# An early square-root activation at the head of the scalar engine's stream, with a small scratch tensor and the wait on the epsilon constant moved up to it

A Trainium2 kernel in raw Bass, reviewed for correctness before it was run.

## The reference

~~~python
import numpy as np
import jax
import jax.numpy as jnp
def _softmax(x, axis=-1):
    return jax.nn.softmax(x, axis=axis)
def _gelu(x):
    return jax.nn.gelu(x, approximate=True)
def _silu(x):
    return jax.nn.silu(x)
def _sigmoid(x):
    return jax.nn.sigmoid(x)
def _layernorm(x, axis=-1, eps=1e-05):
    m = jnp.mean(x, axis=axis, keepdims=True)
    v = jnp.var(x, axis=axis, keepdims=True)
    return (x - m) / jnp.sqrt(v + eps)
def _scatter_add(tgt, idx, src, axis=0):
    return tgt.at[idx].add(src)
def _segment_sum(src, seg, n):
    return jax.ops.segment_sum(src, seg, n)
kernel_name = 'mk_decoder_preln_d1_seqx_r4_daf4ae'
def setup_inputs(seed: int=0):
    np.random.seed(seed)
    _w = jnp.asarray
    def _rec_inputs():
        import jax
        import jax.numpy as jnp
        _rk = jax.random.key(seed)
        x = -0.000125 + 0.9999 * jax.random.normal(jax.random.fold_in(_rk, 1), (2, 512, 1024), jnp.float32)
        _lenS = 512 - jax.random.randint(jax.random.fold_in(_rk, 7), (2,), 0, max(1, 512 // 4) + 1, jnp.int32)
        _lenS2 = 1024 - jax.random.randint(jax.random.fold_in(_rk, 8), (2,), 0, max(1, 1024 // 4) + 1, jnp.int32)
        _ctx_4096P = jax.random.normal(jax.random.fold_in(_rk, 11), (2, 16, 1024), jnp.float32)
        _ctx_4096c = jax.random.dirichlet(jax.random.fold_in(_rk, 511), 0.3 * jnp.ones((16,), jnp.float32), (2, 1024))
        _ctx_4096t = jnp.einsum('bsk,bkd->bsd', _ctx_4096c, _ctx_4096P)
        _ctx_4096t = _ctx_4096t * jax.lax.rsqrt(jnp.mean(jnp.square(_ctx_4096t)) + 1e-12) * 0.953939
        ctx_4096 = -5.72187e-05 + 0.999849 * (_ctx_4096t + 0.3 * jax.random.normal(jax.random.fold_in(_rk, 611), (2, 1024, 1024), jnp.float32))
        return (x, ctx_4096)
    x, ctx_4096 = _rec_inputs()
    def _L0_attn_setup():
        import jax, jax.numpy as jnp
        import numpy as np
        H = 1024
        D = H // 4
        key = jax.random.key(seed)
        k1, k2, k3, k4, k5 = jax.random.split(key, 5)
        x = jax.random.normal(k1, (4, 1024, H), dtype=jnp.float32)
        s_in = 1.0 / np.sqrt(H)
        Wqkv = jax.random.normal(k2, (H, 3 * D), dtype=jnp.float32) * s_in
        bqkv = jax.random.normal(k3, (3 * D,), dtype=jnp.float32) * 0.01
        Wo = jax.random.normal(k4, (D, H), dtype=jnp.float32) * (1.0 / np.sqrt(D))
        bo = jax.random.normal(k5, (H,), dtype=jnp.float32) * 0.01
        return {'x': x, 'Wqkv': Wqkv, 'bqkv': bqkv, 'Wo': Wo, 'bo': bo}
    _L0_attn_all = _L0_attn_setup()
    _L0_attn_in = {k: v for k, v in _L0_attn_all.items() if k in ('Wqkv', 'bqkv', 'Wo', 'bo')}
    del _L0_attn_all
    def _L0_xattn_setup():
        import jax, jax.numpy as jnp
        import numpy as np
        QMIN = 0.0
        QMAX = 255.0
        def fake_quant(x, scale, zp):
            s = scale.reshape(())
            z = zp.reshape(())
            q = jnp.clip(jnp.round(x / s + z), QMIN, QMAX)
            return (q - z) * s
        key = jax.random.key(seed)
        k1, k2 = jax.random.split(key)
        B, M, K, N = (4, 512, 1024, 1024)
        x1 = jax.random.normal(k1, (B, M, K), dtype=jnp.float32)
        x2 = jax.random.normal(k2, (B, K, N), dtype=jnp.float32)
        x1_scale = jnp.full((1,), 8.0 / 255.0, dtype=jnp.float32)
        x1_zp = jnp.full((1,), 128.0, dtype=jnp.float32)
        x2_scale = jnp.full((1,), 8.0 / 255.0, dtype=jnp.float32)
        x2_zp = jnp.full((1,), 128.0, dtype=jnp.float32)
        return {'x1': x1, 'x2': x2, 'x1_scale': x1_scale, 'x1_zp': x1_zp, 'x2_scale': x2_scale, 'x2_zp': x2_zp}
    _L0_xattn_all = _L0_xattn_setup()
    _L0_xattn_in = {k: v for k, v in _L0_xattn_all.items() if k in ('x1_scale', 'x1_zp', 'x2_scale', 'x2_zp')}
    del _L0_xattn_all
    def _L0_ffn_setup():
        import jax, jax.numpy as jnp
        import numpy as np
        DIM = 1024
        INTER = 3584
        SPARSITY = 64
        RANK = 16
        key = jax.random.key(seed)
        ks = jax.random.split(key, 5)
        B, T = (64, 1)
        x = jax.random.normal(ks[0], (B, T, DIM), dtype=jnp.float32)
        c1_w = jax.random.normal(ks[1], (RANK, DIM), dtype=jnp.float32) * (1.0 / np.sqrt(DIM))
        c2_w = jax.random.normal(ks[2], (INTER, RANK), dtype=jnp.float32) * (1.0 / np.sqrt(RANK))
        w1 = jax.random.normal(ks[3], (INTER, DIM), dtype=jnp.float32) * (1.0 / np.sqrt(DIM))
        w2t = jax.random.normal(ks[4], (INTER, DIM), dtype=jnp.float32) * (1.0 / np.sqrt(INTER))
        return {'x': x, 'c1_w': c1_w, 'c2_w': c2_w, 'w1': w1, 'w2t': w2t}
    _L0_ffn_all = _L0_ffn_setup()
    _L0_ffn_in = {k: v for k, v in _L0_ffn_all.items() if k in ('c1_w', 'c2_w', 'w1', 'w2t')}
    del _L0_ffn_all
    return {'x': x, 'ctx_4096': ctx_4096, 'L0_attn_Wqkv': _L0_attn_in['Wqkv'], 'L0_attn_bqkv': _L0_attn_in['bqkv'], 'L0_attn_Wo': _L0_attn_in['Wo'], 'L0_attn_bo': _L0_attn_in['bo'], 'L0_xattn_x1_scale': _L0_xattn_in['x1_scale'], 'L0_xattn_x1_zp': _L0_xattn_in['x1_zp'], 'L0_xattn_x2_scale': _L0_xattn_in['x2_scale'], 'L0_xattn_x2_zp': _L0_xattn_in['x2_zp'], 'L0_ffn_c1_w': _L0_ffn_in['c1_w'], 'L0_ffn_c2_w': _L0_ffn_in['c2_w'], 'L0_ffn_w1': _L0_ffn_in['w1'], 'L0_ffn_w2t': _L0_ffn_in['w2t']}
def reference(x, ctx_4096, L0_attn_Wqkv, L0_attn_bqkv, L0_attn_Wo, L0_attn_bo, L0_xattn_x1_scale, L0_xattn_x1_zp, L0_xattn_x2_scale, L0_xattn_x2_zp, L0_ffn_c1_w, L0_ffn_c2_w, L0_ffn_w1, L0_ffn_w2t):
    import jax
    import jax.numpy as jnp
    def _L0_attn_ref(x, Wqkv, bqkv, Wo, bo):
        import jax, jax.numpy as jnp
        import numpy as np
        H = 1024
        D = H // 4
        B, S, C = x.shape
        d = C // 4
        qkv = jnp.einsum('bsc,cf->bsf', x, Wqkv) + bqkv
        qkv = qkv.reshape(B, S, 3, d)
        q, k, v = (qkv[:, :, 0], qkv[:, :, 1], qkv[:, :, 2])
        scale = 1.0 / jnp.sqrt(jnp.float32(d)).astype(x.dtype)
        attn = jnp.einsum('bqd,bkd->bqk', q, k) * scale
        attn = jax.nn.softmax(attn, axis=-1)
        out = jnp.einsum('bqk,bkd->bqd', attn, v)
        return jnp.einsum('bqd,dc->bqc', out, Wo) + bo
    def _L0_xattn_ref(x1, x2, x1_scale, x1_zp, x2_scale, x2_zp):
        import jax, jax.numpy as jnp
        import numpy as np
        QMIN = 0.0
        QMAX = 255.0
        def fake_quant(x, scale, zp):
            s = scale.reshape(())
            z = zp.reshape(())
            q = jnp.clip(jnp.round(x / s + z), QMIN, QMAX)
            return (q - z) * s
        q1 = fake_quant(x1, x1_scale, x1_zp)
        q2 = fake_quant(x2, x2_scale, x2_zp)
        return jnp.matmul(q1, q2)
    def _L0_ffn_ref(x, c1_w, c2_w, w1, w2t):
        import jax, jax.numpy as jnp
        import numpy as np
        DIM = 1024
        INTER = 3584
        SPARSITY = 64
        RANK = 16
        B, T, M = x.shape
        xf = x.reshape(B * T, M)
        inter = xf @ c1_w.T @ c2_w.T
        n_blocks = INTER // SPARSITY
        blk = inter.reshape(B * T, n_blocks, SPARSITY)
        idx = jnp.argmax(blk, axis=-1) + jnp.arange(0, INTER, SPARSITY)
        w1_g = w1[idx]
        w2_g = w2t[idx]
        h = jax.nn.relu(jnp.einsum('bkm,bm->bk', w1_g, xf))
        out = jnp.einsum('bk,bkm->bm', h, w2_g)
        return out.reshape(B, T, M)
    x = x + _L0_attn_ref(_layernorm(x, axis=-1), L0_attn_Wqkv, L0_attn_bqkv, L0_attn_Wo, L0_attn_bo)
    x = x + _L0_xattn_ref(_layernorm(x, axis=-1), ctx_4096, L0_xattn_x1_scale, L0_xattn_x1_zp, L0_xattn_x2_scale, L0_xattn_x2_zp)
    x = x + _L0_ffn_ref(_layernorm(x, axis=-1), L0_ffn_c1_w, L0_ffn_c2_w, L0_ffn_w1, L0_ffn_w2t)
    return x
_drawn_inputs = setup_inputs
def setup_inputs(seed=0):
    import zlib
    import numpy as np
    out = dict(_drawn_inputs(seed))
    spreads = {}
    factors = {'L0_attn_bqkv': 3.873,
     'L0_attn_bo': 4.13,
     'L0_ffn_c1_w': 8.0,
     'L0_ffn_c2_w': 8.0,
     'L0_ffn_w1': 8.0,
     'L0_ffn_w2t': 8.0}
    for name, (base, spread) in spreads.items():
        noise = np.random.default_rng([zlib.crc32(name.encode()), seed]).standard_normal(out[name].shape)
        drawn = base * np.exp(spread * noise) if base else spread * noise
        out[name] = jnp.asarray(drawn.astype(out[name].dtype))
    for name, factor in factors.items():
        out[name] = (out[name] * factor).astype(out[name].dtype)
    return out
~~~

## The kernel before

This version passed the check below.

Parts that the change does not touch are left out, as marked.

~~~python
from contextlib import ExitStack
import concourse.bass as bass
from concourse import mybir
P = 128
F32 = mybir.dt.float32
F32R = mybir.dt.float32r
BF16 = mybir.dt.bfloat16
ALU = mybir.AluOpType
ACT = mybir.ActivationFunctionType
AX = mybir.AxisListType
KB = 1024
BANK = 512
U1_BANK = 5
RING = 6
EPS = 1e-5
ROUND = 12582912.0
QMAX = 255.0
CENTRE = 128.0
def job_order():
    both = lambda kind, a: [(kind, a, 0), (kind, a, 1)]
    jobs = both("T1", 0) + both("T1", 1) + both("T1", 2) + [("V", 0, 0)] + both("T1", 3) + [("V", 0, 1)]
    jobs += [("Q", 0, 0), ("Q", 0, 1)] + both("T1", 4) + [("Q", 0, 2)] + both("T1", 5)
    jobs += [("Q", 0, 3)] + both("T1", 6) + both("T1", 7)
    jobs += [("S", 0, i) for i in range(4)]
    jobs += [("Q", 1, c) for c in range(4)] + both("V", 1)
    jobs += [("PT", 0, i) for i in range(4)] + [("S", 1, i) for i in range(4)] + both("O", 0)
    jobs += [("PT", 1, i) for i in range(4)]
    for t in range(4):
        jobs += both("WO", t)
    jobs += both("O", 1) + both("CB", 0)
    for t in range(4, 8):
        jobs += both("WO", t)
    jobs += both("CB", 1)
    for t in range(7):
        jobs += both("XA", t)
    jobs += both("T3", 0) + both("T3", 1) + both("XA", 7)
    for t in range(2, 6):
        jobs += both("T3", t)
    jobs += [("U", 0)] + both("T3", 6) + both("T3", 7)
    return jobs
JOBS = job_order()
NJ = len(JOBS)
HIDDEN_0 = [(0, 0), (1, 0), (0, 1), (1, 1), (2, 0), (3, 0), (2, 1), (3, 1)]
HIDDEN = [(0, 0), (0, 1), (1, 0), (1, 1), (2, 0), (3, 0), (2, 1), (3, 1)]
CHAINS = [(0, 0, 2), (0, 2, 2), (0, 4, 4), (1, 0, 4), (1, 4, 2), (1, 6, 2), (2, 0, 4), (2, 4, 2), (2, 6, 2)]
W_ORDER = (2, 0, 1)
HI_KINDS = ("T1", "Q", "V", "PT", "O", "T3")
def nth(*job):
    return JOBS.index(job)
def last_in(b):
    return max(n for n in range(NJ) if n % RING == b)
def nth_hi(*job):
    return sum(j[0] in HI_KINDS for j in JOBS[:nth(*job)])
def nth_chain(rnd, t):
    return next(n for n, (r, first, count) in enumerate(CHAINS) if r == rnd and first <= t < first + count)
def decoder_layer(nc, x_in, ctx_in, wqkv, bqk, bv, wo, bo, s1, z1, s2, z2, c1, c2, w1, w2, out):
    D = x_in.shape[2]
    NT = x_in.shape[0]
    NB = 2
    TB = NT // NB
    KD = D // P
    HD = wqkv.shape[3]
    DC = HD // P
    RANK = c1.shape[2]
    SLOTS = P // RANK
    BLK = 64
    NG = c2.shape[0]
    GH = c2.shape[2]
    GJ = GH // P
    SB = TB * P
    SCALE = 1.0 / 16.0
    assert (D, NT, HD, GH, SB, HD ** 0.5) == (1024, 8, 256, BANK, BANK, 1 / SCALE)
    base = (nc.sbuf_base + 31) // 32 * 32
    def at(name, kb, shape, dt):
        t = nc.alloc_sbuf_tensor_at(name, shape, dt, offset=base + int(kb * KB))
        size = 2 if dt == BF16 else 4
        for d in shape[1:]:
            size *= d
        assert base + int(kb * KB) + size <= nc.sbuf_usable_end, name
        return t
    x = at("x", 0, [P, NT, D], F32)
    xT_hi = [at(f"xT_hi{b}", 32 + 32 * b, [P, KD, SB], F32R) for b in range(NB)]
    xT_lo = [at(f"xT_lo{b}", 48 + 32 * b, [P, KD, SB], F32R) for b in range(NB)]
    W_hi = at("W_hi", 96, [P, 3, KD, HD], F32R)
    W_lo = at("W_lo", 120, [P, 3, KD, HD], F32R)
    W_raw = at("W_raw", 168, [P, 3, KD, HD], F32)
    q_hi, q_lo, k_hi, k_lo, v_hi, v_lo = (
        [at(f"{n}{b}", 144 + 24 * b + 4 * i, [P, TB, HD] if n[0] == "v" else [P, DC, SB], F32R) for b in range(NB)]
        for i, n in enumerate(("q_hi", "q_lo", "k_hi", "k_lo", "v_hi", "v_lo")))
    xn = at("xn", 192, [P, 2, D], F32)
    ctx_raw = at("ctx_raw", 48, [P, 2, D], F32)
    ctx_slot = [ctx_raw[:, 0, :], ctx_raw[:, 1, :], xn[:, 0, :], xn[:, 1, :]]
    probs = at("probs", 56, [P, TB, SB], F32)
    q2 = [at("q2_0", 32, [P, KD, D], BF16), at("q2_1", 96, [P, KD, D], BF16)]
    pT_hi = at("pT_hi", 64, [P, TB, SB], F32R)
    pT_lo = at("pT_lo", 72, [P, TB, SB], F32R)
    oT_hi = at("oT_hi", 80, [P, DC, SB], F32R)
    oT_lo = at("oT_lo", 84, [P, DC, SB], F32R)
    Wo_raw = at("Wo_raw", 88, [P, DC, D], F32)
    Wo_hi = at("Wo_hi", 112, [P, DC, D], F32R)
    Wo_lo = at("Wo_lo", 120, [P, DC, D], F32R)
    pairs = at("pairs", 136, [P, KD // 2, D], BF16)
    q2_sum = at("q2_sum", 88, [P, NB, D], F32R)
    ones_r = at("ones_r", 204, [P, P], F32R)
    corr = at("corr", 128, [P, NB, D], F32)
    q1 = at("q1", 136, [P, 4, D], BF16)
    q1T = at("q1T", 160, [P, 2, KD, P], BF16)
    xn3 = [at(f"xn3_{i}", kb, [P, D], F32) for i, kb in enumerate((112, 116, 184, 188))]
    c1_raw = at("c1_raw", 120, [P, KD, RANK], F32)
    c1_cut = at("c1_cut", 121, [P, KD, SLOTS, RANK], F32R)
    u_hi = at("u_hi", 125, [P, SB], F32)
    u_lo = at("u_lo", 203, [P, SB], F32)
    h_hi = at("h_hi", 96, [P, GJ, NT * P], F32R)
    h_lo = at("h_lo", 112, [P, GJ, NT * P], F32R)
    w2_lo = at("w2_lo", 128, [P, GJ, D], F32R)
    w1_hi = at("w1_hi", 144, [P, 2, KD, P], F32R)
    w1_lo = at("w1_lo", 152, [P, 2, KD, P], F32R)
    w2_hi = at("w2_hi", 160, [P, GJ, D], F32R)
    w_raw = at("w_raw", 176, [P, 2, D], F32)
    maskT = at("maskT", 184, [P, GJ, NT * P], BF16)
    u_stack = at("u_stack", 192, [P, NT * P], F32R)
    c2_raw = at("c2_raw", 196, [P, GH], F32)
    c2_stack = at("c2_stack", 198, [P, GH], F32R)
    cand = at("cand", 200, [P, GH], BF16)
    pick = at("pick", 201, [P, GH], BF16)
    order = at("order", 202, [P, GH], BF16)
    bo_b = at("bo_b", 200, [P, D], F32)
    bv_b = at("bv_b", 204, [P, HD], F32)
    smalls = [205.0]
    def small(name, shape, dt):
        t = at(name, smalls[0], shape, dt)
        size = 2 if dt == BF16 else 4
        for d in shape[1:]:
            size *= d
        smalls[0] += (size + 31) // 32 * 32 / KB
        return t
    id_f = small("id_f", [P, P], F32)
    id_b = small("id_b", [P, P], BF16)
    bqk_s = small("bqk_s", [P, 2 * DC], F32)
    uncentre = small("uncentre", [P, 1], F32)
    stats = small("stats", [P, NT, 12], F32)
    mv = small("mv", [P, NT, 2], F32)
    eps = small("eps", [P, 1], F32)
    sdev = small("sdev", [P, NT], F32)
    rinv = small("rinv", [P, NT], F32)
    newt = small("newt", [P, NT], F32)
    rstd = small("rstd", [P, NT], F32)
    nmr = small("nmr", [P, NT], F32)
    qp = small("qp", [P, 4], F32)
    qd = small("qd", [P, 8], F32)
    inv1, inv2, s12, d1, d2, cs, rb_mul, rb_add = (qd[:, i:i + 1] for i in range(8))
    smax = small("smax", [P, NT], F32)
    nbias = small("nbias", [P, NT], F32)
    qmul = small("qmul", [P, NT], F32)
    qadd = small("qadd", [P, NT], F32)
    psum_row = small("psum_row", [P, NT], F32)
    q1_sum = small("q1_sum", [P, NT], F32)
    pinv = small("pinv", [P, NT], F32)
    rowbias = small("rowbias", [P, NT], F32)
    mslot = small("mslot", [P, 2], F32)
    bmax = small("bmax", [P, GH // BLK], F32)
    cmax = small("cmax", [P, GH // BLK], BF16)
    with ExitStack() as ctx:
        bank = [ctx.enter_context(nc.psum_tensor(f"bank{i}", [P, BANK], F32)) for i in range(8)]
        score_bank = bank[6]
        u_bank = [bank[nth("U", 0) % RING], bank[U1_BANK]]
        q1T_bank = bank[7][:, :].bitcast(BF16)
        maskT_bank = bank[7][:, 0:BANK // 2].bitcast(BF16)
        def sem(name):
            return ctx.enter_context(nc.semaphore(name))
        x_loaded = [sem(f"x_loaded{t}") for t in range(NT)]
        W_loaded = [[sem(f"W_loaded{i}_{h}") for h in range(2)] for i in range(3)]
        bias_loaded = sem("bias_loaded")
        qp_loaded = sem("qp_loaded")
        ctx_loaded = [sem(f"ctx_loaded{i}") for i in range(4)]
        Wo_loaded = sem("Wo_loaded")
        c1_loaded = sem("c1_loaded")
        c2_loaded = sem("c2_loaded")
        w_loaded = [sem(f"w_loaded{i}") for i in range(2)]
        stored = sem("stored")
        ident_zeroed = sem("ident_zeroed")
        ident_ready = sem("ident_ready")
        id_b_ready = sem("id_b_ready")
        order_ready = sem("order_ready")
        qp_ready = sem("qp_ready")
        mm_done = sem("mm_done")
        hi_done = sem("hi_done")
        bank_free = sem("bank_free")
        vec = sem("vec")
        mv_done = sem("mv_done")
        eps_ready = sem("eps_ready")
        sdev_ready = sem("sdev_ready")
        rstd_ready = sem("rstd_ready")
        normed = sem("normed")
        vbias_added = sem("vbias_added")
        W_hi_done = sem("W_hi_done")
        W_lo_done = sem("W_lo_done")
        bo_added = sem("bo_added")
        nbias_ready = sem("nbias_ready")
        exp_done = sem("exp_done")
        Wo_hi_done = sem("Wo_hi_done")
        Wo_lo_done = sem("Wo_lo_done")
        ctx_scaled = sem("ctx_scaled")
        ctx_rounded = sem("ctx_rounded")
        q2_done = sem("q2_done")
        q1_rounded = sem("q1_rounded")
        q1_done = sem("q1_done")
        q1T_done = sem("q1T_done")
        q1T_copied = sem("q1T_copied")
        uncentre_ready = sem("uncentre_ready")
        ones_r_ready = sem("ones_r_ready")
        pairs_added = sem("pairs_added")
        summing = sem("summing")
        q2_summed = sem("q2_summed")
        rowbias_ready = sem("rowbias_ready")
        corr_added = sem("corr_added")
        c1_done = sem("c1_done")
        u1_done = sem("u1_done")
        u_stacked = sem("u_stacked")
        w_hi_done = sem("w_hi_done")
        w_lo_done = sem("w_lo_done")
        c2_done = sem("c2_done")
        score_done = sem("score_done")
        score_read = sem("score_read")
        pick_ready = sem("pick_ready")
        maskT_done = sem("maskT_done")
        maskT_copied = sem("maskT_copied")
        relu_masked = sem("relu_masked")
        h_hi_done = sem("h_hi_done")
        def job_bank(*job):
            return bank[nth(*job) % RING]
        PER = 2 * GJ + 2 * NT
        WSEQ = [("w1", 0), ("w1", 1), ("w2", 0), ("w2", 1), ("w1", 2), ("w2", 2), ("w1", 3), ("w2", 3)]
        NW = len(WSEQ)
        UNIT_BANK = [(0, 1, 4, 5, 2, 3)[u % 6] for u in range(2 * NT)]
        def hidden_nth(g, j, half):
            return g * PER + (NJ + hidden_pos(g, j, half))
        def unit_nth(g, u):
            return g * PER + (NJ + 2 * GJ + u)
        def hidden_pos(g, j, half):
            return (HIDDEN_0 if isinstance(g, int) and g == 0 else HIDDEN).index((j, half))
        def prev_unit_on(b):
            return max(u for u in range(2 * NT) if UNIT_BANK[u] == b)
        block = ctx.enter_context(nc.Block())
        @block.sync
        def _(sp):
            def load_x(*tiles):
                for t in tiles:
                    sp.dma_start(x[:, t, :], x_in[t]).then_inc(x_loaded[t], 16)
            def load_W(i):
                for h in range(2):
                    k = slice(h * KD // 2, (h + 1) * KD // 2)
                    sp.dma_start(W_raw[:, i, k, :], wqkv[i][:, k, :]).then_inc(W_loaded[i][h], 16)
            load_x(0, 1)
            load_W(W_ORDER[0])
            load_x(2, 3)
            for dst, src in ((bqk_s[:, :], bqk), (bv_b[:, :], bv.partition_broadcast(P)),
                             (bo_b[:, :], bo.partition_broadcast(P))):
                sp.dma_start(dst, src).then_inc(bias_loaded, 16)
            load_W(W_ORDER[1])
            load_x(4, 5)
            load_W(W_ORDER[2])
            load_x(6, 7)
            for i, src in enumerate((s1, z1, s2, z2)):
                sp.dma_start(qp[:, i:i + 1], src.partition_broadcast(P)).then_inc(qp_loaded, 16)
            sp.wait_ge(mm_done, nth("T1", 7, 1) + 1)
            for i in range(NB * KD):
                if i >= 4:
                    sp.wait_ge(q2_done, i - 3)
                sp.dma_start(ctx_slot[i % 4], ctx_in[i]).then_inc(ctx_loaded[i % 4], 16)
            def load_w(which, j, g, slot):
                src = w1 if which == "w1" else w2
                sp.dma_start(w_raw[:, slot, :], src[g * GJ + j]).then_inc(w_loaded[slot], 16)
            def load_c2(g):
                for i in range(SLOTS):
                    sp.dma_start(c2_raw[RANK * i:RANK * (i + 1), :], c2[g]).then_inc(c2_loaded, 16)
            sp.wait_ge(mm_done, nth("O", 1, 1) + 1)
            load_w(*WSEQ[0], 0, 0)
            load_w(*WSEQ[1], 0, 1)
            sp.wait_ge(mm_done, nth("WO", 7, 1) + 1)
            sp.dma_start(c1_raw[:, :, :], c1).then_inc(c1_loaded, 16)
            sp.wait_ge(q1_done, NT)
            load_c2(0)
            def group(g, last):
                if not last:
                    sp.wait_ge(c2_done, g + 1)
                    load_c2(g + 1)
                for i in range(NW - 2 if last else NW):
                    sp.wait_ge(w_lo_done, g * NW + (i + 1))
                    which, j = WSEQ[(i + 2) % NW]
                    load_w(which, j, g + 1 if i + 2 >= NW else g, i % 2)
            with sp.Fori(0, NG - 1) as g:
                group(g, False)
            group(NG - 1, True)
            for t in range(NT - 1):
                sp.wait_ge(bank_free, unit_nth(NG - 1, 2 * t + 1) + 1)
                sp.dma_start(out[t], x[:, t, :]).then_inc(stored, 16)
            for n in range(2):
                c = slice(n * BANK, (n + 1) * BANK)
                sp.wait_ge(bank_free, unit_nth(NG - 1, 2 * (NT - 1) + n) + 1)
                sp.dma_start(out[NT - 1][:, c], x[:, NT - 1, c]).then_inc(stored, 16)
            sp.wait_ge(stored, 16 * (NT + 1))
        @block.gpsimd
        def _(pool):
            nc.gpsimd.memset(id_f[:, :], 0.0).then_inc(ident_zeroed, 1)
            pool.wait_ge(ident_zeroed, 1)
            nc.gpsimd.affine_select(out=id_f[:, :], in_=id_f[:, :], compare_op=ALU.not_equal, fill=1.0,
                                    base=0, pattern=[[-1, P]], channel_multiplier=1).then_inc(ident_ready, 1)
            for n, i in enumerate(W_ORDER):
                for h in range(2):
                    pool.wait_ge(W_hi_done, 2 * n + h + 1)
                    k = slice(h * KD // 2, (h + 1) * KD // 2)
                    nc.gpsimd.tensor_tensor(W_lo[:, i, k, :], W_raw[:, i, k, :], W_hi[:, i, k, :].bitcast(F32),
                                            ALU.subtract).then_inc(W_lo_done, 1)
            pool.wait_ge(bias_loaded, 48)
            for t in range(NT):
                pool.wait_ge(normed, t + 1)
                nc.gpsimd.tensor_tensor(x[:, t, :], x[:, t, :], bo_b[:, :], ALU.add).then_inc(bo_added, 1)
            SUMS = (KD // 2 - 2) + (KD - 2)
            def sum_q2(b):
                s = q2_sum[:, b, :]
                if b == 0:
                    pool.wait_ge(pairs_added, 1)
                    tiles = [pairs[:, i, :] for i in range(KD // 2)]
                else:
                    pool.wait_ge(q2_done, 2 * KD)
                    tiles = [q2[b][:, i, :] for i in range(KD)]
                add = tiles[0]
                for i in range(1, len(tiles)):
                    if i == len(tiles) - 1:
                        nc.gpsimd.tensor_tensor(s, add, tiles[i], ALU.add).then_inc(q2_summed, 1)
                    else:
                        nc.gpsimd.tensor_tensor(s, add, tiles[i], ALU.add).then_inc(summing, 1)
                        pool.wait_ge(summing, i + (KD // 2 - 2 if b else 0))
                        add = s.bitcast(F32)
            for i in range(NB * KD):
                pool.wait_ge(ctx_rounded, i + 1)
                if i == KD:
                    pool.wait_ge(mm_done, nth("Q", 1, 3) + 1)
                nc.gpsimd.tensor_scalar(q2[i // KD][:, i % KD, :], ctx_slot[i % 4], -(ROUND + CENTRE), 1.0,
                                        ALU.add, ALU.mult).then_inc(q2_done, 1)
                if i == NB * KD - 3:
                    sum_q2(0)
            sum_q2(1)
            def add_corr(t):
                pool.wait_ge(normed, NT + t + 1)
                pool.wait_ge(rowbias_ready, t + 1)
                pool.wait_ge(bank_free, nth("CB", t // TB, 1) + 1)
                nc.gpsimd.tensor_tensor(x[:, t, :], x[:, t, :], corr[:, t // TB, :], ALU.add).then_inc(summing, 1)
                pool.wait_ge(summing, SUMS + t + 1)
                nc.gpsimd.tensor_scalar(x[:, t, :], x[:, t, :], rowbias[:, t:t + 1], 1.0, ALU.add,
                                        ALU.mult).then_inc(corr_added, 1)
            for t in range(NT):
                add_corr(t)
            nc.gpsimd.iota(order[:, :].rearrange("p (b w) -> p b w", w=BLK), pattern=[[0, GH // BLK], [-1, BLK]],
                           base=BLK, channel_multiplier=0,
                           allow_small_or_imprecise_dtypes=True).then_inc(order_ready, 1)
            def cut_w(g, i):
                which, j = WSEQ[i % NW]
                pool.wait_ge(w_hi_done, g * NW + (i + 1))
                hi, lo = (w1_hi[:, j % 2], w1_lo[:, j % 2]) if which == "w1" else (w2_hi[:, j], w2_lo[:, j])
                raw = w_raw[:, i % 2, :]
                if which == "w1":
                    raw = raw.rearrange("p (k m) -> p k m", k=KD)
                nc.gpsimd.tensor_tensor(lo, raw, hi.bitcast(F32), ALU.subtract).then_inc(w_lo_done, 1)
            cut_w(0, 0)
            cut_w(0, 1)
            for i in range(2, NW):
                cut_w(0, i)
            with pool.Fori(1, NG) as g:
                for i in range(NW):
                    cut_w(g, i)
        @block.scalar
        def _(act):
            def roots(rnd, t):
                n = nth_chain(rnd, t)
                s = slice(t, t + CHAINS[n][2])
                if n == 0:
                    act.wait_ge(eps_ready, 1)
                act.wait_ge(mv_done, rnd * NT + s.stop)
                nc.scalar.activation(sdev[:, s], mv[:, s, 1], ACT.Sqrt, bias=eps[:, 0:1],
                                     scale=1.0).then_inc(sdev_ready, 1)
            def norm(rnd, t):
                act.wait_ge(rstd_ready, nth_chain(rnd, t) + 1)
                if rnd == 0 and t >= 2:
                    act.wait_ge(mm_done, nth("T1", t - 2, 1) + 1)
                if rnd == 1 and t < 2:
                    act.wait_ge(q2_done, 2 * KD - 1 + t)
                if rnd == 1 and t >= 2:
                    act.wait_ge(q1_done, t - 1)
                if rnd == 2 and t >= 4:
                    act.wait_ge(mm_done, nth("T3", t - 4, 1) + 1)
                dst = xn3[t % 4][:, :] if rnd == 2 else xn[:, t % 2, :]
                mul, add = (qmul, qadd) if rnd == 1 else (rstd, nmr)
                func = ACT.Relu if rnd == 1 else ACT.Identity
                nc.scalar.activation(dst, x[:, t, :], func, bias=add[:, t:t + 1],
                                     scale=mul[:, t:t + 1]).then_inc(normed, 1)
            def hi_T(rnd, t, h):
                job = ("T1" if rnd == 0 else "T3", t, h)
                act.wait_ge(mm_done, nth(*job) + 1)
                nc.scalar.activation(
                    xT_hi[t // TB][:, 4 * h:4 * h + 4, (t % TB) * P:(t % TB + 1) * P],
                    job_bank(*job)[:, :].rearrange("p (k m) -> p k m", k=4), ACT.Copy).then_inc(hi_done, 1)
            def hi_W(i, h):
                act.wait_ge(W_loaded[i][h], 16)
                k = slice(h * KD // 2, (h + 1) * KD // 2)
                nc.scalar.activation(W_hi[:, i, k, :], W_raw[:, i, k, :], ACT.Copy).then_inc(W_hi_done, 1)
            def hi_Q(b, c):
                act.wait_ge(mm_done, nth("Q", b, c) + 1)
                if b == 0 and c == 0:
                    act.wait_ge(bias_loaded, 48)
                if b == 1 and c == 0:
                    act.wait_ge(W_lo_done, 6)
                dst = (q_hi if c < DC else k_hi)[b]
                nc.scalar.activation(dst[:, c % DC, :], job_bank("Q", b, c)[:, :], ACT.Identity,
                                     bias=bqk_s[:, c:c + 1], scale=1.0).then_inc(hi_done, 1)
            def hi_V(b, i):
                act.wait_ge(vbias_added, 2 * b + i + 1)
                nc.scalar.activation(v_hi[b][:, 2 * i:2 * i + 2, :],
                                     job_bank("V", b, i)[:, :].rearrange("p (t d) -> p t d", t=2),
                                     ACT.Copy).then_inc(hi_done, 1)
            def exp(b, i):
                n = b * TB + i
                act.wait_ge(nbias_ready, n + 1)
                if b == 0 and i == 0:
                    act.wait_ge(mm_done, nth("V", 0, 1) + 1)
                if b == 1:
                    act.wait_ge(mm_done, nth("PT", 0, i) + 1)
                nc.scalar.activation(probs[:, i, :], job_bank("S", b, i)[:, :], ACT.Exp, bias=nbias[:, n:n + 1],
                                     scale=SCALE, accum_out=psum_row[:, n:n + 1]).then_inc(exp_done, 1)
            def hi_PT(b, i):
                act.wait_ge(mm_done, nth("PT", b, i) + 1)
                nc.scalar.activation(pT_hi[:, :, i * P:(i + 1) * P],
                                     job_bank("PT", b, i)[:, :].rearrange("p (k m) -> p k m", k=TB),
                                     ACT.Copy).then_inc(hi_done, 1)
            def hi_O(b, c):
                act.wait_ge(mm_done, nth("O", b, c) + 1)
                nc.scalar.activation(oT_hi[:, c, :], job_bank("O", b, c)[:, :], ACT.Copy).then_inc(hi_done, 1)
            def scale_ctx(i):
                act.wait_ge(ctx_loaded[i % 4], 16 * (i // 4 + 1))
                nc.scalar.activation(ctx_slot[i % 4], ctx_slot[i % 4], ACT.Relu, bias=qp[:, 3:4],
                                     scale=inv2).then_inc(ctx_scaled, 1)
            def copy_q1T(t):
                act.wait_ge(q1T_done, t + 1)
                if t >= 2:
                    act.wait_ge(mm_done, nth("XA", t - 2, 1) + 1)
                nc.scalar.activation(q1T[:, t % 2, :, :], q1T_bank.rearrange("p (k m) -> p k m", k=KD),
                                     ACT.Copy).then_inc(q1T_copied, 1)
            def centre_q1(t):
                act.wait_ge(q1_rounded, t + 1)
                if t == 0:
                    act.wait_ge(uncentre_ready, 1)
                    act.wait_ge(q2_summed, 1)
                if t >= 4:
                    act.wait_ge(q1T_done, t - 3)
                nc.scalar.activation(q1[:, t % 4, :], xn[:, t % 2, :], ACT.Identity, bias=uncentre[:, 0:1], scale=1.0,
                                     accum_out=q1_sum[:, t:t + 1]).then_inc(q1_done, 1)
            def hi_w(g, i):
                which, j = WSEQ[i % NW]
                act.wait_ge(w_loaded[i % 2], g * (16 * NW // 2) + 16 * (i // 2 + 1))
                if which == "w1":
                    gg, jj = (g + i // NW, j - 2) if j >= 2 else (g + i // NW - 1, j + 2)
                    if isinstance(gg, int) and gg < 0:
                        act.wait_ge(mm_done, nth("O", 0, 1) + 1)
                    else:
                        act.wait_ge(mm_done, hidden_nth(gg, jj, 1) + 1)
                    dst = w1_hi[:, j % 2]
                else:
                    act.wait_ge(mm_done, hidden_nth(g, 0, 0))
                    dst = w2_hi[:, j]
                raw = w_raw[:, i % 2, :]
                if which == "w1":
                    raw = raw.rearrange("p (k m) -> p k m", k=KD)
                nc.scalar.activation(dst, raw, ACT.Copy).then_inc(w_hi_done, 1)
            def copy_maskT(g, t):
                act.wait_ge(maskT_done, g * NT + (t + 1))
                if not (isinstance(g, int) and g == 0):
                    act.wait_ge(relu_masked, g * 2 * GJ)
                nc.scalar.activation(maskT[:, :, t * P:(t + 1) * P],
                                     maskT_bank.rearrange("p (j m) -> p j m", j=GJ),
                                     ACT.Copy).then_inc(maskT_copied, 1)
            def hi_h(g, j, half):
                act.wait_ge(relu_masked, g * 2 * GJ + (hidden_pos(g, j, half) + 1))
                nc.scalar.activation(h_hi[:, j, half * SB:(half + 1) * SB], bank[2 * (j % 2) + half][:, :],
                                     ACT.Copy).then_inc(h_hi_done, 1)
            def both(f, *a):
                f(*a, 0)
                f(*a, 1)
            roots(0, 0)
            hi_W(W_ORDER[0], 0)
            norm(0, 0)
            norm(0, 1)
            hi_W(W_ORDER[0], 1)
            both(hi_T, 0, 0)
            both(hi_T, 0, 1)
            roots(0, 2)
            norm(0, 2)
            norm(0, 3)
            both(hi_T, 0, 2)
            both(hi_W, W_ORDER[1])
            hi_V(0, 0)
            both(hi_T, 0, 3)
            both(hi_W, W_ORDER[2])
            hi_V(0, 1)
            roots(0, 4)
            norm(0, 4)
            norm(0, 5)
            hi_Q(0, 0)
            hi_Q(0, 1)
            both(hi_T, 0, 4)
            norm(0, 6)
            hi_Q(0, 2)
            both(hi_T, 0, 5)
            norm(0, 7)
            hi_Q(0, 3)
            both(hi_T, 0, 6)
            both(hi_T, 0, 7)
            for i in range(TB):
                exp(0, i)
            act.wait_ge(qp_ready, 1)
            for i in range(4):
                scale_ctx(i)
            for c in range(4):
                hi_Q(1, c)
                scale_ctx(2 * c + 4)
                scale_ctx(2 * c + 5)
            hi_V(1, 0)
            scale_ctx(12)
            scale_ctx(13)
            hi_V(1, 1)
            act.wait_ge(mm_done, nth("V", 1, 1) + 1)
            act.dma_start(Wo_raw[:, :, :], wo).then_inc(Wo_loaded, 16)
            for i in range(TB):
                hi_PT(0, i)
            act.wait_ge(Wo_loaded, 16)
            nc.scalar.activation(Wo_hi[:, :, :], Wo_raw[:, :, :], ACT.Copy).then_inc(Wo_hi_done, 1)
            for i in range(TB):
                exp(1, i)
            scale_ctx(14)
            scale_ctx(15)
            hi_O(0, 0)
            hi_O(0, 1)
            for i in range(TB):
                hi_PT(1, i)
            hi_O(1, 0)
            hi_O(1, 1)
            roots(1, 0)
            norm(1, 0)
            norm(1, 1)
            centre_q1(0)
            norm(1, 2)
            centre_q1(1)
            copy_q1T(0)
            norm(1, 3)
            centre_q1(2)
            copy_q1T(1)
            roots(1, 4)
            centre_q1(3)
            norm(1, 4)
            norm(1, 5)
            copy_q1T(2)
            centre_q1(4)
            centre_q1(5)
            roots(1, 6)
            copy_q1T(3)
            norm(1, 6)
            norm(1, 7)
            centre_q1(6)
            copy_q1T(4)
            centre_q1(7)
            copy_q1T(5)
            copy_q1T(6)
            roots(2, 0)
            norm(2, 0)
            norm(2, 1)
            copy_q1T(7)
            norm(2, 2)
            norm(2, 3)
            roots(2, 4)
            both(hi_T, 2, 0)
            both(hi_T, 2, 1)
            norm(2, 4)
            norm(2, 5)
            hi_w(0, 0)
            both(hi_T, 2, 2)
            both(hi_T, 2, 3)
            roots(2, 6)
            both(hi_T, 2, 4)
            norm(2, 6)
            norm(2, 7)
            both(hi_T, 2, 5)
            both(hi_T, 2, 6)
            both(hi_T, 2, 7)
            hi_w(0, 1)
            hi_w(0, 2)
            hi_w(0, 3)
            for t in range(3):
                copy_maskT(0, t)
            copy_maskT(0, 3)
            hi_h(0, 0, 0)
            hi_h(0, 1, 0)
            hi_w(0, 4)
            hi_w(0, 5)
            copy_maskT(0, 4)
            hi_w(0, 6)
            copy_maskT(0, 5)
            copy_maskT(0, 6)
            copy_maskT(0, 7)
            for n, (j, half) in enumerate(HIDDEN_0[2:]):
                hi_h(0, j, half)
                if n == 2:
                    hi_w(0, 7)
            with act.Fori(0, NG - 1) as g:
                for t in range(NT - 1):
                    copy_maskT(g + 1, t)
                    if t == 2:
                        hi_w(g, NW)
                    if t == 4:
                        hi_w(g, NW + 1)
                hi_w(g + 1, 2)
                hi_w(g + 1, 3)
                copy_maskT(g + 1, NT - 1)
                both(hi_h, g + 1, 0)
                hi_w(g + 1, 4)
                hi_w(g + 1, 5)
                both(hi_h, g + 1, 1)
                hi_w(g + 1, 6)
                hi_w(g + 1, 7)
                for j, half in HIDDEN[4:]:
                    hi_h(g + 1, j, half)
        @block.vector
        def _(dve):
            chained = [0]
            def link(ins, off=0):
                chained[0] += 1
                ins.then_inc(vec, 1)
                dve.wait_ge(vec, chained[0] + off)
            def free(ins):
                ins.then_inc(bank_free, 1)
            def stats_of(t, kind=None):
                for n in range(2):
                    if kind:
                        dve.wait_ge(bank_free, nth(kind, t, n) + 1)
                    ins = nc.vector.bn_stats(stats[:, t, 6 * n:6 * n + 6], x[:, t, n * BANK:(n + 1) * BANK])
                link(ins)
                nc.vector.bn_aggr(mv[:, t, :], stats[:, t, :]).then_inc(mv_done, 1)
            def norm_scale(rnd, t):
                n = nth_chain(rnd, t)
                s = slice(t, t + CHAINS[n][2])
                mean, var = mv[:, s, 0], mv[:, s, 1]
                dve.wait_ge(sdev_ready, n + 1)
                link(nc.vector.reciprocal(rinv[:, s], sdev[:, s]))
                link(nc.vector.scalar_tensor_tensor(newt[:, s], rinv[:, s], -0.5, rinv[:, s], ALU.mult, ALU.mult))
                link(nc.vector.scalar_tensor_tensor(newt[:, s], var, EPS, newt[:, s], ALU.add, ALU.mult))
# ... lines 655 to 790 left out
            def add_unit(g, u):
# ... lines 792 to 794 left out
                free(nc.vector.tensor_tensor(x[:, t, c], bank[UNIT_BANK[u]][:, :], x[:, t, c], ALU.add))
            nc.vector.memset(eps[:, :], EPS).then_inc(eps_ready, 1)
            nc.vector.memset(uncentre[:, :], -(ROUND + CENTRE)).then_inc(uncentre_ready, 1)
            def first_stats(*tiles):
# ... lines 799 to 1253 left out
def kernel(x, ctx_4096, L0_attn_Wqkv, L0_attn_bqkv, L0_attn_Wo, L0_attn_bo, L0_xattn_x1_scale, L0_xattn_x1_zp,
# ... lines 1255 to 1260 left out
    B, S, D = x.shape
    HD = D // 4
# ... lines 1263 to 1282 left out
    args = [nc.dram_tensor(n, a.shape, mybir.dt.from_np(a.dtype), kind="ExternalInput").ap() for n, a in arrays.items()]
    out = nc.dram_tensor("out", (nt, P, D), F32, kind="ExternalOutput").ap()
# ... lines 1285 to 1288 left out
~~~

## The change

The first layer norm needs a square root on the scalar engine as soon as its statistics are ready, and the activation table for it has to be loaded first. The change issues a one-column square root of the epsilon constant at the start of the scalar stream, so the table load happens while the first tiles of x are still arriving. The result goes to a new scratch column that nothing reads. The wait for the constant moves from the first call of `roots` to just before this early instruction.

~~~diff
--- before.py
+++ after.py
@@ -140,8 +140,9 @@
     uncentre = small("uncentre", [P, 1], F32)
     stats = small("stats", [P, NT, 12], F32)
     mv = small("mv", [P, NT, 2], F32)
     eps = small("eps", [P, 1], F32)
+    eps_root = small("eps_root", [P, 1], F32)
     sdev = small("sdev", [P, NT], F32)
     rinv = small("rinv", [P, NT], F32)
     newt = small("newt", [P, NT], F32)
     rstd = small("rstd", [P, NT], F32)
@@ -374,10 +375,8 @@
         def _(act):
             def roots(rnd, t):
                 n = nth_chain(rnd, t)
                 s = slice(t, t + CHAINS[n][2])
-                if n == 0:
-                    act.wait_ge(eps_ready, 1)
                 act.wait_ge(mv_done, rnd * NT + s.stop)
                 nc.scalar.activation(sdev[:, s], mv[:, s, 1], ACT.Sqrt, bias=eps[:, 0:1],
                                      scale=1.0).then_inc(sdev_ready, 1)
             def norm(rnd, t):
@@ -485,8 +484,10 @@
                                      ACT.Copy).then_inc(h_hi_done, 1)
             def both(f, *a):
                 f(*a, 0)
                 f(*a, 1)
+            act.wait_ge(eps_ready, 1)
+            nc.scalar.activation(eps_root[:, :], eps[:, 0:1], ACT.Sqrt)
             roots(0, 0)
             hi_W(W_ORDER[0], 0)
             norm(0, 0)
             norm(0, 1)
~~~

## The check

The check is the build for the chip, then a run in the instruction-level simulator with its race detector on. The run must end, and the outputs must be finite and agree with the reference within bounds. The ways it can end:

A. it passes
B. a data race: two accesses to the same memory (SBUF, PSUM or DRAM) that nothing orders, a PSUM bank conflict among them
C. a semaphore race: a wait that different increments can meet, or an increment or clear that is not ordered with a wait and can change what the wait sees
D. deadlock or hang: instructions wait on each other for ever, whether the build finds the cycle, the simulator stops, or the run times out
E. NaN or inf turns up in an output or on the way
F. wrong values: finite, but they differ from the reference by more than the check allows
G. a read of memory that was never written or still holds another tile's data, or an access out of bounds
H. the build refuses the kernel: no space, an operand or instruction that the hardware rules do not allow, or a check of the builder such as low-precision accumulation
I. the chip stops the program with an error

## The review, before the run

**Space for the new column (the place that deserves the least trust).** `small` allocates upward from 205 KiB and rounds each entry to 32 bytes.
- `id_f` and `id_b` take 768 bytes, `bqk_s` and `uncentre` 64, `stats` 384, `mv` 64 and `eps` 32, which makes 1312.
- The five columns `sdev` to `nmr` take 160, `qp` and `qd` 64, `smax` to `rowbias` 256, and `mslot`, `bmax` and `cmax` 96. The old total is 1888 bytes.
- With `eps_root` the total is 1920 bytes, so the end is 206.875 KiB above `base`.

The Trainium skill's page "SBUF — State Buffer" gives about 208 KiB usable on trn2. That leaves roughly 1.1 KiB for `sbuf_base` and its rounding, and the change consumes 32 bytes of it. The assert against `nc.sbuf_usable_end` should hold.

**Moved addresses.** Every small after `eps` shifts by 32 bytes. All starts remain multiples of 32, so fp32 and bf16 alignment is kept. The region below does not move: `bv_b` covers 204 to 205 KiB and `u_lo` covers 203 to 205 KiB. Nothing placed by a fixed offset reaches past 205 KiB, so `eps_root` aliases no other tensor.

**`eps`: writer and reader.** The vector engine writes it with `nc.vector.memset(eps[:, :], EPS).then_inc(eps_ready, 1)`. The scalar engine now executes `act.wait_ge(eps_ready, 1)` immediately before its first read. No visible code writes `eps` again.

**The removed wait in `roots`.** `if n == 0` selected only chain 0, which is `roots(0, 0)`. That call is the next thing in the scalar stream after the new instruction. The wait still precedes it, and every later `roots`, in program order on the same engine. The ordering that the race detector must see is therefore unchanged.

**Deadlock.** The memset is the first instruction the vector stream emits at top level after its function definitions, and it waits on nothing. The scalar stream used to block on the same semaphore at the same place, so no new cycle appears. The wait on `mv_done` follows as before.

**Semaphore counts.** The new activation carries no `then_inc`, so `sdev_ready` still receives one increment per chain. `dve.wait_ge(sdev_ready, n + 1)` in `norm_scale` keeps its meaning. Had the early square root incremented it, every chain would have been released one step too soon. `eps_ready` is still incremented once and the scalar stream still waits for 1.

**`eps_root`: writer and reader.** It has one writer, one write and no reader. No loop repeats the instruction. An engine instruction without an increment has a precedent here: the first `bn_stats` of each pair in `stats_of` has none.

**Operands.** Input `eps[:, 0:1]` and output `eps_root[:, :]` are both `[128, 1]` fp32 in SBUF. PSUM is not touched.

**Default bias.** This is the only visible non-`Copy` activation without an explicit bias. The defaults are a bias of zero and a scale of one. The Trainium skill's page "ScalarE: Activation LUTs" allows scale and bias as immediates or per-partition operands. If the builder supplies the zero from a constant tensor, its initialisation must precede the block. A small build or race risk remains there.

**Numerics.** The square root of 1e-5 is about 0.00316, which is finite and is discarded. All 128 partitions of `eps` were written by the memset, so there is no unwritten read. The layer-norm computation uses the same operands as before. An activation-table load changes timing only.

**Timing side effects.** The scalar engine spends a little time earlier, and all of its hand-offs remain explicit semaphore waits. None of the visible ones relies on relative speed.

Chances: A 94%, B 1.5%, C 0.5%, D 0.5%, E 0.5%, F 0.5%, G 0.5%, H 1.5%, I 0.5%.

Forecast: A.

## The result

The version passed the check.

## An earlier try

An earlier version of this change failed with a data race:

~~~text
RaceCondition: Single-core race (core 0)
WRITE(sdev_118) without proper synchronization with prior op WRITE(sdev_118) which is Activation instruction #1, but this WRITE is only synchronized with Activation instructions through #0.
Prior Instruction I-524 : ACT Activation wait:S[eps_ready]>=1 out=[dt.float32@sdev_118_set:[[8, 128], [1, 1]]] in=[dt.float32@eps_117_set:[[1, 128], [1, 1]], 0, 1, 0] func=ActivationFunctionType.Sqrt 
Current Instruction I-526 : ACT Activation wait:S[mv_done]>=2 out=[dt.float32@sdev_118_set:[[8, 128], [1, 2]]] in=[dt.float32@mv_116_set+1:[[16, 128], [2, 2]], dt.float32@eps_117_set:[[1, 128], [1, 1]], 1, 0] func=ActivationFunctionType.Sqrt  update:S[sdev_ready]++1
~~~

From that version to this one:

~~~diff
--- before.py
+++ after.py
@@ -135,18 +135,19 @@
         smalls[0] += (size + 31) // 32 * 32 / KB
         return t
     id_f = small("id_f", [P, P], F32)
     id_b = small("id_b", [P, P], BF16)
     bqk_s = small("bqk_s", [P, 2 * DC], F32)
     uncentre = small("uncentre", [P, 1], F32)
     stats = small("stats", [P, NT, 12], F32)
     mv = small("mv", [P, NT, 2], F32)
     eps = small("eps", [P, 1], F32)
+    eps_root = small("eps_root", [P, 1], F32)
     sdev = small("sdev", [P, NT], F32)
     rinv = small("rinv", [P, NT], F32)
     newt = small("newt", [P, NT], F32)
     rstd = small("rstd", [P, NT], F32)
     nmr = small("nmr", [P, NT], F32)
     qp = small("qp", [P, 4], F32)
     qd = small("qd", [P, 8], F32)
     inv1, inv2, s12, d1, d2, cs, rb_mul, rb_add = (qd[:, i:i + 1] for i in range(8))
     smax = small("smax", [P, NT], F32)
@@ -479,19 +480,19 @@
                                      ACT.Copy).then_inc(maskT_copied, 1)
             def hi_h(g, j, half):
                 act.wait_ge(relu_masked, g * 2 * GJ + (hidden_pos(g, j, half) + 1))
                 nc.scalar.activation(h_hi[:, j, half * SB:(half + 1) * SB], bank[2 * (j % 2) + half][:, :],
                                      ACT.Copy).then_inc(h_hi_done, 1)
             def both(f, *a):
                 f(*a, 0)
                 f(*a, 1)
             act.wait_ge(eps_ready, 1)
-            nc.scalar.activation(sdev[:, 0:1], eps[:, 0:1], ACT.Sqrt)
+            nc.scalar.activation(eps_root[:, :], eps[:, 0:1], ACT.Sqrt)
             roots(0, 0)
             hi_W(W_ORDER[0], 0)
             norm(0, 0)
             norm(0, 1)
             hi_W(W_ORDER[0], 1)
             both(hi_T, 0, 0)
             both(hi_T, 0, 1)
             roots(0, 2)
             norm(0, 2)
~~~

## Which parts matter

Each of these was run through the same check:

- the change without its part at lines 378 to 379 (from `if n == 0:`) of the kernel before: passed the check
- the change without its part at lines 489 to 489 (from `roots(0, 0)`) of the kernel before: passed the check

## Why

**The scratch column decides it.** The earlier try differs from this version only in where the early square root writes, and in the allocation that needs. It wrote `nc.scalar.activation(sdev[:, 0:1], eps[:, 0:1], ACT.Sqrt)`. Next in the scalar stream, `roots(0, 0)` uses `CHAINS[0] = (0, 0, 2)` and so writes `sdev[:, 0:2]`. Both instructions write column 0.

Both writers are on the scalar engine, in program order. The detector still refused them: the second write "is only synchronized with Activation instructions through #0", while the first was instruction #1. The early activation has no `then_inc`, and the wait of the second, `mv_done>=2`, counts vector work. Nothing told the second instruction that the first had finished.

In this version the early result goes to `eps_root[:, :]`. That column has one write and no reader, so no second access needs ordering.

**The read of `eps` by the early instruction.** The vector engine executes `nc.vector.memset(eps[:, :], EPS).then_inc(eps_ready, 1)`. The scalar stream has `act.wait_ge(eps_ready, 1)` directly before the early square root. No other visible wait precedes that read. The early square root without this wait was not run.

**The read of `eps` in `roots`.** The wait inside `roots` is gone. Two runs bear on this.
- With the old wait in `roots` kept as well, the check passed. The second wait on a value already reached does no harm.
- With the early pair left out and the old wait removed, the scalar stream as printed has no wait on `eps_ready`, and the check passed too.

So in this check `roots` does not need that semaphore. The likely reason is `act.wait_ge(mv_done, rnd * NT + s.stop)`. The `bn_aggr` that raises `mv_done` should come later in the vector stream than the memset, although the calls are left out. The detector's wording "through #0" suggests that a wait covers its producer engine's instructions up to the one that incremented. That reading is an inference, not a tool statement.

**The counts.** The early activation increments nothing, so `sdev_ready` rises once per chain and `dve.wait_ge(sdev_ready, n + 1)` keeps its meaning. Attaching that semaphore to the early instruction would let the vector engine take `reciprocal` of `sdev` one chain early (not run).

**Space and operands.** The smalls now total 1920 bytes from 205 KiB, ending at 206.875 KiB above `base`. The build accepted this through the assert on `nc.sbuf_usable_end`. The earlier try's message shows the early activation's operands as the `eps` tensor followed by `0, 1, 0`. In the `roots` instruction, the first of those three places holds the `eps` bias. The default bias is therefore a literal zero, not a constant tensor.

**Not settled.** The run without the early pair shows that the detector accepts the read of `eps` in `roots` without a wait on `eps_ready`, but no run isolates which order covers that read. No timing is shown, so whether the early table load shortens the kernel is open.

## On a chip

The Trainium skill's page "ScalarE: Activation LUTs" says that the compiler back end places table loads and that an activation whose function is missing from the active set gives a wrong result without a fault. The simulator pass does not show that placement on a chip, nor whether the early square root saves the roughly 2.7 µs that the page gives for a switch of set.

## The review in hindsight

The review was right, and the deciding step was "It has one writer, one write and no reader." That is the property the earlier try lacked. The review did not say why it matters: it supported the missing increment by the precedent of the first `bn_stats`, and never stated that two overlapping scalar-engine writes would have needed a wait or an explicit drain between them to satisfy the detector.

One statement was right but asks for more than this check needed: "The ordering that the race detector must see is therefore unchanged." The moved wait does still precede every `roots`, but the wording treats the wait on `eps_ready` as required for the read of `eps` there. The run without the early pair passed with no such wait in the printed scalar stream, so another order, most likely through `mv_done`, suffices there.

Its suspicion about the default bias was fair on the code alone. The operand list in the earlier try's message closes it. The space sum, named as the place of least trust, was correct, but the more delicate choice was the destination of the discarded result.

## What to carry to other kernels

When an instruction is added only for a side effect, such as loading an activation table, check its destination first. Its result should go to memory that no other instruction writes or reads, unless a wait or an explicit drain orders the two. Program order on one engine did not satisfy the race detector for two overlapping scalar-engine writes, even though the first value was discarded. Check as well that the added instruction has its own wait for its input and leaves existing semaphore counts alone.
